# A change to a kernel

A Trainium2 kernel in raw Bass. Each change is traced through the code before it is run; then its result is given, and at the end why.

## The inputs

From the reference program:

~~~python
kernel_name = 'mk_vit_tower_postln_d2_tok_img1024_r4_d6d796'
~~~

The reference program's inputs, by name, type and shape:

~~~text
x: float32 [16, 96, 96, 3]
L0_tok_W_proj: float32 [256, 768]
L0_tok_b_proj: float32 [256]
L0_tok_pos_emb: float32 [36, 256]
L0_attn_Wq: float32 [256, 256]
L0_attn_Wk: float32 [64, 256]
L0_attn_Wv: float32 [64, 256]
L0_attn_W1: float32 [1024, 256]
L0_attn_W2: float32 [256, 1024]
L0_ffn_fast_b: float32 [16, 16]
L0_ffn_w_fc: float32 [1024, 256]
L0_ffn_w_proj: float32 [256, 1024]
L0_ffn_u: float32 [1024, 16]
L0_ffn_v: float32 [16, 256]
L0_ffn_gate: float32 []
L1_attn_Wqkv: float32 [256, 768]
L1_attn_Wout: float32 [256, 256]
L1_ffn_ln_w: float32 [256]
L1_ffn_ln_b: float32 [256]
L1_ffn_router_w: float32 [256, 8]
L1_ffn_gate_w: float32 [8, 256, 512]
L1_ffn_up_w: float32 [8, 256, 512]
L1_ffn_down_w: float32 [8, 512, 256]
L1_ffn_sh_gate: float32 [256, 512]
L1_ffn_sh_up: float32 [256, 512]
L1_ffn_sh_down: float32 [512, 256]
~~~

## The kernel

This version passes the check below. Parts that the changes do not touch are left out, as marked.

~~~python
from contextlib import ExitStack
import numpy as np
import concourse.bass as bass
from concourse import mybir
ALU = mybir.AluOpType
ACT = mybir.ActivationFunctionType
F32 = mybir.dt.float32
F32R = mybir.dt.float32r
BF16 = mybir.dt.bfloat16
I32 = mybir.dt.int32
AX = mybir.AxisListType
P = 128
IMAGES = 16
SEQ = 36
TOK = IMAGES * SEQ
HALF = TOK // 2
PAD = 608
D = 256
DC = D // P
PATCH = 768
PC = PATCH // P
HID = 1024
HC = HID // P
HD = 16
KVW = 4 * HD
# ... lines 26 to 29 left out
EXPERTS = 8
INNER = 512
IC = INNER // P
# ... lines 33 to 35 left out
SLOTS = EXPERTS
STEPS = TOK // PART - 1
assert SLOTS * PART >= TOK - PART
SETS = 4
# ... lines 40 to 44 left out
CONST = {}
# ... lines 46 to 51 left out
def program(nc, patches, w_patch, patch_bias, pos, qkv0, w1, w2, w_fc, w_proj, u, v, fast_b, gate, qkv1, w_out,
            ln_w, ln_b, ln_w_row, ln_b_row, router, experts, shared, consts, out):
    ctx = ExitStack()
    with ctx:
        def sb(name, shape, dt=F32):
            return ctx.enter_context(nc.sbuf_tensor(name, shape, dt))
        def sem(name):
            return ctx.enter_context(nc.semaphore(name))
# ... lines 60 to 74 left out
        pat_sb = under(6, 0, PC, TOK)
# ... lines 76 to 80 left out
        w1_sb = nc.alloc_sbuf_tensor_at("w1_sb", [P, DC, HID], F32, offset=next_place())
# ... lines 82 to 90 left out
        wo_sb = sb("wo_sb", [P, DC, D])
# ... lines 92 to 99 left out
        late = sb("late", [P, 4096])
        osb = late[:, 1536:2560].rearrange("p (n r d) -> p n r d", n=2, r=2)
# ... lines 102 to 105 left out
        oT = sb("oT", [P, DC, TOK])
# ... lines 107 to 125 left out
        t1 = oT[0:RANK, 0, :]
# ... lines 127 to 132 left out
        ident, ones = const("ident"), const("ones")
# ... lines 134 to 136 left out
        smax, srec = sm(32), sm(32)
# ... lines 138 to 146 left out
        yrow = late[:, NT * D:NT * D + SLOTS * D].rearrange("p (a b) -> p a b", a=SLOTS)
        empty = late[:, NT * D + NT * ROW:NT * D + NT * ROW + ROW]
        sflat = soft[:, :, :, :].rearrange("p a b c -> p (a b c)")
        slot_x = sflat[:, 0:SLOTS * ROW].rearrange("p (a b) -> p a b", a=SLOTS)
        xsT = sflat[:, SLOTS * ROW:SLOTS * ROW + 2 * DC * SLOT].rearrange("p (n c t) -> p n c t", n=2, c=DC)
        shmid = big[:, 0:IC * TOK].rearrange("p (a b) -> p a b", a=IC)
        _b = IC * TOK
        mids = big[:, _b:_b + 2 * INNER].rearrange("p (n a) -> p n a", n=2)
        hmT = oT[:, :, :].rearrange("p a b -> p (a b)")[:, 0:2 * INNER].rearrange("p (n c t) -> p n c t", n=2, c=IC)
        lg, gt8, ohot, tmp8 = sm(48), sm(48), sm(48), sm(48)
        half, q4, ratio, here1, here2, ids8 = sm(TH), sm(TH), sm(NT), sm(NT), sm(NT), sm(SLOTS)
# ... lines 158 to 160 left out
        eslot = sm(SLOTS)
        ystats, ymv, yrstd = sm(6), sm(2 * SLOTS), sm(SLOTS)
        posi = sb("posi", [P, NT], I32)
        eint = sb("eint", [P, SLOTS], I32)
        wk = sb("wk", [P, SLOTS * EXPERTS])
        yidx = sb("yidx", [P, SLOTS], I32)
        bidx = sb("bidx", [P, SLOTS], I32)
        ps = ctx.enter_context(nc.psum_tensor("ps", [P, 8, 512], F32))
# ... lines 169 to 175 stand in the diff
        dve_step = sem("dve_step")
        embedded = sem("embedded")
        h_ready = sem("h_ready")
        pads_zero = sem("pads_zero")
        qk_done = sem("qk_done")
        w_grouped = sem("w_grouped")
# ... lines 182 to 188 left out
        k_ready = sem("k_ready")
        k_ready2 = sem("k_ready2")
        s_done = sem("s_done")
        s_sub = sem("s_sub")
        s_exp = sem("s_exp")
        ring_full = sem("ring_full")
# ... lines 195 to 200 stand in the diff
        hi_ready = sem("hi_ready")
        sq_ready = sem("sq_ready")
        x_hi_ready = sem("x_hi_ready")
        x_lo_ready = sem("x_lo_ready")
        t_hi_ready = sem("t_hi_ready")
        t_lo_ready = sem("t_lo_ready")
# ... lines 207 to 209 left out
        mid_ready = sem("mid_ready")
        down_done = sem("down_done")
# ... lines 212 to 241 left out
        slot_ld = [sem(f"slot_ld{s}") for s in range(SLOTS)]
        xs_done, xs_out = sem("xs_done"), sem("xs_out")
        gu_done, th_done, mids_ready = sem("gu_done"), sem("th_done"), sem("mids_ready")
        gated = sem("gated")
        hmT_done, hmT_out = sem("hmT_done"), sem("hmT_out")
# ... lines 247 to 250 left out
        base_ld = [sem(f"base_ld{s}") for s in range(SLOTS)]
# ... lines 252 to 261 left out
        def model(n, H):
            return 4 + 2 * H if n < 2 else 6 * H
        def normed(n, H):
            return 4 + 2 * H if n < 2 else 2 + 2 * H
        def shared_bank(t):
            return (2, 4, 6, 3, 5, 7)[t]
        def up_bank(i, g):
            return (4 if i == 1 else 6 if i % 2 else 0) + g
        def third(H, m):
# ... lines 271 to 276 stand in the diff
            return 3 if n < 2 else 4
        def raw_at(n):
            return 3 * n if n < 2 else 6 + 4 * (n - 2)
        def raw_bank(n, i):
            return (5 + i) if n == 1 else i
        block = ctx.enter_context(nc.Block())
# ... lines 283 to 285 left out
        ring = {}
        for _layer in range(2):
            _steps = [("v", _layer, _s) for _s in range(SETS if _layer else 1)]
            for _s in range(SETS):
                _n = SETS * _layer + _s
# ... lines 291 to 293 left out
            _steps.append(("o", SETS * _layer + SETS - 1))
            for _step in _steps:
                ring[_step] = len(ring)
        def ring_bank(*step):
            return 4 + ring[step] % 2
        def values_at(n):
            return ring[("v", n // SETS, n % SETS if n >= SETS else n // 2)] + 1
        def h_at(stage, H):
            return 4 * stage + 2 * H + 2
        @block.sync
        def _(sp):
            def half_images(H, j):
# ... lines 306 to 314 stand in the diff
            for j in range(3):
                half_images(1, j)
            sp.dma_start(cst[:], consts).then_inc(L["consts"], 16)
            for dst, src in ((u_sb[:], u), (v_sb[:], v), (fb_sb[:], fast_b),
                             (gate_sb[:], gate), (lnw[:], ln_w), (lnb[:], ln_b), (router_sb[:], router)):
                sp.dma_start(dst, src).then_inc(L["small"], 16)
            sp.dma_start(fc_nat, w_fc).then_inc(L["fc"], 16)
            sp.dma_start(w1_sb[:], w1).then_inc(L["w1"], 16)
            sp.wait_ge(o_done, SETS)
            sp.dma_start(w2_sb[:], w2).then_inc(L["w2"], 16)
            sp.dma_start(proj_nat, w_proj).then_inc(L["proj"], 16)
            sp.dma_start(qkv1_sb[:], qkv1).then_inc(L["qkv1"], 16)
            sp.dma_start(wo_sb[:], w_out).then_inc(L["wo"], 16)
            for e in (0, 1, None, 2, 6, 7, 3, 4, 5):
                if e is None:
                    sp.wait_ge(tern_done, 4)
                    sp.dma_start(sh[:], shared).then_inc(L["shared"], 16)
                    continue
                if e == 2:
                    sp.wait_ge(down_done, 8)
                if e == 3:
                    sp.wait_ge(o_done, 2 * SETS)
                sp.dma_start(ex[:, e * EW:(e + 1) * EW], experts[e]).then_inc(in_ex[e], 16)
            sp.wait_ge(zero_ready, 2)
            for s in range(SLOTS):
                sp.dma_start(slot_in[s * SLOT:(s + 1) * SLOT, :], empty).then_inc(slots_zero, 16)
            sp.wait_ge(scattered, 16 * NT)
            for s in range(SLOTS):
                sp.dma_start(slot_x[:, s, :], slot_in[s * SLOT:(s + 1) * SLOT, :]).then_inc(slot_ld[s], 16)
            for H in range(2):
                sp.wait_ge(base_ready, TH * H + TH)
                sp.dma_start(base_rows[H * HALF:(H + 1) * HALF, :].rearrange("(t p) d -> p t d", p=TILE),
                             tm[0:TILE, TH * H:TH * H + TH, :]).then_inc(base_out, 16)
            sp.wait_ge(y_st[0], 16 * (SLOTS // 2))
            sp.wait_ge(y_st[1], 16 * (SLOTS // 2))
        @block.gpsimd
        def _(pool):
# ... lines 352 to 360 left out
            for hh in range(2):
                nc.gpsimd.memset(v17[64 * hh:64 * hh + 64, :, :, hh:16:2, HD:HD + 1].rearrange(
                    "p q r h d -> p (q r) h d"), 1.0).then_inc(v_ones, 1)
                pool.wait_ge(v_ones, hh + 1)
            pool.wait_ge(L["consts"], 16)
            nc.gpsimd.tensor_copy(mask_bf[:, 0:P], ident).then_inc(mask_ready, 1)
# ... lines 367 to 373 left out
            pool.wait_ge(o_done, SETS)
            nc.gpsimd.memset(fb4[:, :, :], 0.0).then_inc(fb_zero, 1)
            pool.wait_ge(fb_zero, 1)
            pool.wait_ge(L["small"], 16 * 7)
            nc.gpsimd.tensor_copy(fb4[:, :, 0:RANK],
                                  fb_sb[:, :].unsqueeze(1).to_broadcast([RANK, 4, RANK])).then_inc(fb_ready, 1)
# ... lines 380 to 382 left out
            for i in range(2 * HC):
                pool.wait_ge(relu_ready, i + 1)
                if i >= 4:
                    pool.wait_ge(mid_ready, 2 * HC + i - 3)
                nc.gpsimd.tensor_tensor(squares[:, i % 4, :], relus[:, i % 4, :], relus[:, i % 4, :],
                                        ALU.mult).then_inc(sq_ready, 1)
            rsqrt(2)
            pool.wait_ge(up_done, 4 * HC)
            pool.wait_ge(mid_ready, 4 * HC)
            nc.gpsimd.memset(vflat[:, 0:512], 0.0).then_inc(v_again, 1)
            pool.wait_ge(v_again, 1)
            for hh in range(2):
                nc.gpsimd.memset(v17[64 * hh:64 * hh + 64, 0, 0:2, hh:16:2, HD:HD + 1], 1.0).then_inc(v_ones, 1)
                pool.wait_ge(v_ones, hh + 3)
            rsqrt(3)
            pool.wait_ge(down_done, 8)
# ... lines 399 to 412 left out
            pool.wait_ge(o_done, 2 * SETS)
# ... lines 414 to 416 left out
            pool.wait_ge(ring_full, ring[("o", 2 * SETS - 1)] + 1)
# ... lines 418 to 422 left out
            pool.wait_ge(slots_zero, 16 * SLOTS)
# ... lines 424 to 432 left out
            pool.wait_ge(slots_zero, 16 * SLOTS)
# ... lines 434 to 446 left out
        def _(act):
# ... lines 448 to 453 left out
            def v_in_grouped(H):
                if H == 0:
                    act.wait_ge(v_ones, 2)
                act.wait_ge(ring_full, ring[("v", 0, H)] + 1)
# ... lines 458 to 464 left out
                last.then_inc(ring_free, 1)
            def v_in(s):
                if s == 0:
                    act.wait_ge(v_ones, 4)
                act.wait_ge(ring_full, ring[("v", 1, s)] + 1)
# ... lines 470 to 475 left out
                last.then_inc(ring_free, 1)
            def softmax_exp(n):
                for h in range(2):
                    act.wait_ge(s_sub, 2 * n + h + 1)
                    x = soft[:, n % 2, 16 * h:16 * h + 16, 0:SEQ]
                    nc.scalar.activation(x, x, ACT.Exp).then_inc(s_exp, 1)
            def weights_in(n):
                for r in range(4):
                    act.wait_ge(ring_full, ring[("p", n, r)] + 1)
# ... lines 485 to 487 left out
                    nc.scalar.activation(pT[:, 4 * r:4 * r + 4, :, :], src, ACT.Copy).then_inc(ring_free, 1)
            def heads_out(n):
                s = n % SETS
                act.wait_ge(ring_full, ring[("o", n)] + 1)
                nc.scalar.activation(oT[:, :, s * 4 * SEQ:(s + 1) * 4 * SEQ].rearrange("p c (b i) -> p c b i", i=SEQ),
                                     bank(ring_bank("o", n)).rearrange("p (c b i) -> p c b i", c=DC, b=4)[:, :, :, 0:SEQ],
                                     ACT.Copy).then_inc(ring_free, 1)
# ... lines 495 to 499 left out
            def first_tanh(i):
                act.wait_ge(up_done, i + 1)
# ... lines 502 to 537 left out
            for k in range(PC):
                act.dma_start(wp_sb[:, k, :], w_patch[:, k, :]).then_inc(L[f"wp{k}"], 16)
            act.dma_start(qkv0_sb, qkv0).then_inc(L["qkv0"], 16)
            act.wait_ge(L["qkv0"], 16)
            for i, at in enumerate((0, 32, D)):
                src = qkv0_sb[:, :, at - at % D:at - at % D + D].rearrange("p k (g h) -> p k g h", g=4)
                nc.scalar.activation(qk0_sb[:, :, i * P:(i + 1) * P].rearrange("p k (g h) -> p k g h", g=4),
                                     src[:, :, :, at % D:at % D + 32], ACT.Copy).then_inc(w_grouped, 1)
# ... lines 546 to 551 left out
            def ternary_out(r):
# ... lines 553 to 557 left out
                nc.scalar.activation(dst, bank(r % 4), ACT.Copy).then_inc(tern_out, 1)
            def x_high(H):
                for m in range(2):
                    act.wait_ge(fm_done, 2 * H + m + 1)
                    nc.scalar.activation(x_hi[:, m, cols(H)], ps[:, 4 + 2 * H + m, 0:HALF],
                                         ACT.Copy).then_inc(x_hi_ready, 1)
            for r in range(2):
                act.wait_ge(u_done, r + 1)
                nc.scalar.activation(uT[:, r * 512:(r + 1) * 512], bank(r), ACT.Copy).then_inc(u_out, 1)
# ... lines 567 to 571 left out
            def low_rank(H):
                act.wait_ge(t_done, 2 * H + 1)
                nc.scalar.activation(t1[:, cols(H)], ps[0:RANK, 4 + 2 * H, 0:HALF], ACT.Copy).then_inc(t1_ready, 1)
            def high_part(H):
                act.wait_ge(t_done, 2 * H + 2)
                nc.scalar.activation(t4[:, cols(H)], ps[:, 5 + 2 * H, 0:HALF], ACT.Copy).then_inc(t_hi_ready, 1)
# ... lines 578 to 580 left out
            for i in range(2 * HC):
                act.wait_ge(up_done, 2 * HC + i + 1)
# ... lines 583 to 587 left out
                nc.scalar.activation(r_hi[:, i % HC, cols(i // HC)], relus[:, i % 4, :],
# ... lines 589 to 594 left out
            heads_out(2 * SETS - 1)
            def shared_tanh(i):
                act.wait_ge(up_done, 4 * HC + 2 * i + 1)
                nc.scalar.activation(shmid[:, i % IC, cols(i // IC)], ps[:, up_bank(i, 0), 0:HALF], ACT.Tanh,
                                     scale=0.5).then_inc(sh_act, 1)
            def experts_rows(pair):
                act.wait_ge(xe_done, pair + 1)
                for t in (2 * pair, 2 * pair + 1):
                    nc.scalar.activation(xe[0:TILE, t, 0:D], ps[0:TILE, xe_bank(t), (t % 2) * D:(t % 2) * D + D],
                                         ACT.Copy, scale=score[0:TILE, t:t + 1]).then_inc(xe_ready, 1)
# ... lines 605 to 611 left out
            for i in range(2, 2 * IC):
                shared_tanh(i)
            def tokens_out(s):
# ... lines 615 to 617 left out
                nc.scalar.activation(xsT[:, s % 2, :, :], bank(0)[:, 0:2 * SLOT].rearrange("p (c t) -> p c t", c=DC),
                                     ACT.Copy).then_inc(xs_out, 1)
            def gate_tanh(s):
                act.wait_ge(gu_done, s + 1)
                if s >= 2:
                    act.wait_ge(hmT_done, s - 1)
                nc.scalar.activation(mids[:, s % 2, :], bank(1 + 2 * (s % 2)), ACT.Tanh, scale=0.5).then_inc(th_done, 1)
            tokens_out(0)
# ... lines 626 to 636 stand in the diff
                    tokens_out(s + 2)
        @block.vector
        def _(dve):
            chain = [0]
            def link(ins):
                chain[0] += 1
                ins.then_inc(dve_step, 1)
                dve.wait_ge(dve_step, chain[0])
            V = nc.vector
            def embedding(H, m):
                dve.wait_ge(embedded, 2 * H + m + 1)
                V.scalar_tensor_tensor(
                    hT[:, m, cols(H)].rearrange("p (b t) -> p b t", t=SEQ),
                    ps[:, 4 + 2 * H + m, 0:HALF].rearrange("p (b t) -> p b t", t=SEQ), pbias[:, m:m + 1],
                    pos_sb[:, m, :].unsqueeze(1).to_broadcast([P, 8, SEQ]), ALU.add, ALU.add).then_inc(h_ready, 1)
            V.memset(blank[:], 0.0).then_inc(blank_zero, 1)
            dve.wait_ge(L["bias"], 32)
            embedding(0, 0)
            embedding(0, 1)
            def ternary_scale(nat, half, nhalf, scale, name):
                dve.wait_ge(L[name], 16)
                link(V.tensor_reduce(scale, nat, AX.X, ALU.add, apply_absolute_value=True))
                link(V.tensor_scalar(scale, scale, 1.0 / nat.shape[2], 1e-5, ALU.mult, ALU.max))
                V.tensor_scalar(half, scale, 0.5, None, ALU.mult)
                link(V.tensor_scalar(nhalf, scale, -0.5, None, ALU.mult))
            def ternary(nat, half, nhalf, b, scratch_read):
                n = nat.shape[2]
                at = (b % 2) * n if n < HID else 0
                scratch = below[:, at:at + n]
# ... lines 666 to 671 left out
            def rope_swap(n):
# ... lines 673 to 677 left out
                V.stream_shuffle(swp[:, 0:w], raws[n % 2][:, 0:w],
                                 [(i // HD) * HD + (i + HD // 2) % HD for i in range(32)]).then_inc(swapped, 1)
            def rope_sin(n):
                dve.wait_ge(swapped, n + 1)
                dve.wait_ge(L["consts"], 16)
                a = chunks_of(n) * 8
                s4 = swp[:, 0:a * SEQ].rearrange("p (a t) -> p a t", t=SEQ)
                V.tensor_tensor(s4, s4, const("sin").unsqueeze(1).to_broadcast([P, a, SEQ]),
                                ALU.mult).then_inc(sin_done, 1)
            def rope_cos(n):
                a = chunks_of(n) * 8
                r4 = raws[n % 2][:, 0:a * SEQ].rearrange("p (a t) -> p a t", t=SEQ)
                V.tensor_tensor(r4, r4, const("cos").unsqueeze(1).to_broadcast([P, a, SEQ]),
                                ALU.mult).then_inc(cos_done, 1)
            def rope_add(n):
# ... lines 693 to 697 left out
                V.tensor_tensor(k, k, swp[:, 2 * HALF:w], ALU.add).then_inc(k_roped, 1)
                if n == 2:
                    dve.wait_ge(down_done, 8)
                V.tensor_tensor(qT[:, :, cols(n % 2)], raw[:, 0:2 * HALF].rearrange("p (a t) -> p a t", a=2),
                                swp[:, 0:2 * HALF].rearrange("p (a t) -> p a t", a=2), ALU.add).then_inc(roped, 1)
                dve.wait_ge(k_roped, n + 1)
            def rope_k(layer, H):
                c = DC if layer else 1
                V.tensor_scalar(k2[:, 0:c, 0, cols(H)], keys(layer, H), const("odd")[:, 0:1], None,
                                ALU.mult).then_inc(k_ready, 1)
            def scores_max(n):
# ... lines 709 to 711 left out
                if n >= 2:
                    dve.wait_ge(ring_full, ring[("p", n - 2, 3)] + 1)
                if n == 0:
                    dve.wait_ge(vb_zero, 2)
                for h in range(2):
                    part = slice(16 * h, 16 * h + 16)
                    V.tensor_tensor(soft[:, n % 2, part, 0:SEQ].rearrange("p (g h) j -> p g h j", g=2),
                                    ps[:, 2 * h:2 * h + 2, 0:8 * SEQ].rearrange("p g (h j) -> p g h j", j=SEQ),
                                    smax[:, part].rearrange("p (g h) -> p g h", g=2).unsqueeze(3).to_broadcast(
                                        [P, 2, 8, SEQ]), ALU.subtract).then_inc(s_sub, 1)
            def scores_norm(n):
                o17 = ps[:, 6:8, 0:16 * (HD + 1)].rearrange("p r (h d) -> p r h d", d=HD + 1)
                dve.wait_ge(o_done, n + 1)
# ... lines 725 to 733 stand in the diff
                rope_sin(n)
                if layer == 0:
                    embedding(1, 0)
                rope_cos(n)
                rope_add(n)
                rope_k(layer, 0)
# ... lines 740 to 773 left out
            def first_gate(i):
                dve.wait_ge(up_act, i + 1)
                m = mid[:, i % HC, cols(i // HC)]
                V.scalar_tensor_tensor(m, m, 1.0, ps[:, i % 4, 0:HALF], ALU.add, ALU.mult).then_inc(mid_ready, 1)
            def residual(n, H, scale=None):
                for m in range(2):
                    dve.wait_ge(down_done, 4 * n + 2 * H + m + 1)
                    s = 1.0 if scale is None else scale(m)
                    V.scalar_tensor_tensor(xT[:, m, cols(H)], ps[:, model(n, H) + m, 0:HALF], s, hT[:, m, cols(H)],
                                           ALU.mult, ALU.add).then_inc(x_ready, 1)
            def moments(src, n, twice=False):
# ... lines 785 to 793 left out
                V.tensor_scalar(veps[0:TILE, :], mv[0:TILE, 1:2 * TH:2], EPS, None, ALU.add).then_inc(var_ready, 1)
# ... lines 795 to 812 left out
            def moments_twice(H):
# ... lines 814 to 821 left out
                V.scalar_tensor_tensor(q4[0:TILE, :], veps2[0:TILE, :], 4.0, veps[0:TILE, :], ALU.mult,
                                       ALU.mult).then_inc(q4_ready, 1)
            def norm_twice(H):
                dve.wait_ge(o_done, 2 * SETS)
# ... lines 826 to 830 left out
            def feature_major(n, H):
                for m in range(2):
                    dve.wait_ge(fm_done, 4 * n + 2 * H + m + 1)
                    V.tensor_copy(hT[:, m, cols(H)], ps[:, 4 + 2 * H + m, 0:HALF]).then_inc(h_ready, 1)
            def x_low(H):
                for m in range(2):
                    dve.wait_ge(x_hi_ready, 2 * H + m + 1)
                    V.tensor_tensor(x_lo[:, m, cols(H)], ps[:, 4 + 2 * H + m, 0:HALF],
                                    x_hi[:, m, cols(H)].bitcast(F32), ALU.subtract).then_inc(x_lo_ready, 1)
# ... lines 840 to 845 left out
            def square_low(i):
# ... lines 847 to 849 left out
                V.tensor_tensor(r_lo[r], squares[:, i % 4, :], r_hi[r].bitcast(F32),
                                ALU.subtract).then_inc(mid_ready, 1)
            attention(0)
            dve.wait_ge(L["small"], 16 * 7)
# ... lines 854 to 865 left out
            whole = u_sb[:, :, :].unsqueeze(2).to_broadcast(B4)
            u_hi, u_lo = u4[:, :, 0:2, 0:RANK].bitcast(F32R), u4[:, :, 2:4, 0:RANK].bitcast(F32R)
            link(V.tensor_copy(u_hi, whole))
            V.tensor_tensor(u_lo, whole, u4[:, :, 0:2, 0:RANK], ALU.subtract).then_inc(u_ready, 1)
# ... lines 870 to 892 left out
            def shared_gate(i):
# ... lines 894 to 896 left out
                dve.wait_ge(up_done, 4 * HC + 2 * i + 2)
                V.scalar_tensor_tensor(m, m, 0.5, ps[:, up_bank(i, 1), 0:HALF], ALU.mult,
                                       ALU.mult).then_inc(mid_ready, 1)
            def experts_input(H):
                for m in range(2):
                    dve.wait_ge(fm_done, 8 + 2 * H + m + 1)
                    V.tensor_scalar(hT[:, m, cols(H)], ps[:, third(H, m), 0:HALF], lnw[:, m:m + 1],
                                    lnb[:, m:m + 1], ALU.mult, ALU.add).then_inc(h_ready, 1)
# ... lines 905 to 928 left out
            V.tensor_scalar(score[0:TILE, :], score[0:TILE, :], 1.0, 0.5, ALU.add, ALU.mult).then_inc(score_ready, 1)
# ... lines 930 to 946 left out
            link(V.tensor_tensor(w6, rank[0:TILE, :].unsqueeze(2).to_broadcast([TILE, NT, STEPS]),
                                 const("steps")[0:TILE, :].unsqueeze(1).to_broadcast([TILE, NT, STEPS]), ALU.is_ge))
            V.tensor_tensor(here1[0:TILE, :], here1[0:TILE, :], rank[0:TILE, :], ALU.add)
            link(V.tensor_reduce(npart[0:TILE, :], w6, AX.X, ALU.add))
            V.scalar_tensor_tensor(first[0:TILE, :], first[0:TILE, :], float(SLOT), here2[0:TILE, :], ALU.mult,
                                   ALU.subtract)
            link(V.scalar_tensor_tensor(posf[0:TILE, :], npart[0:TILE, :], float(PART), here1[0:TILE, :], ALU.mult,
                                        ALU.add))
            link(V.scalar_tensor_tensor(first[0:TILE, :], npart[0:TILE, :], 1.0, first[0:TILE, :], ALU.min, ALU.mult))
            V.tensor_tensor(posi[0:TILE, :], posf[0:TILE, :], first[0:TILE, :], ALU.add).then_inc(pos_ready, 1)
            link(V.tensor_tensor(send, sstart, nslot, ALU.add))
            ws = wk[:, :].rearrange("p (s e) -> p s e", e=EXPERTS)
            link(V.tensor_tensor(ws, const("slot").unsqueeze(2).to_broadcast([P, SLOTS, EXPERTS]),
                                 send.unsqueeze(1).to_broadcast([P, SLOTS, EXPERTS]), ALU.is_ge))
            link(V.tensor_reduce(eslot, ws, AX.X, ALU.add))
            V.tensor_scalar(eint[:, :], eslot, float(EXPERTS - 1), None, ALU.min).then_inc(pos_ready, 1)
            for i in range(2, 2 * IC):
                shared_gate(i)
            def base(t):
                dve.wait_ge(shdown_done, t + 1)
                V.scalar_tensor_tensor(tm[0:TILE, t, :], xn[0:TILE, t, :], ratio[0:TILE, t:t + 1],
                                       ps[0:TILE, shared_bank(t), 0:D], ALU.mult, ALU.add).then_inc(base_ready, 1)
# ... lines 969 to 971 left out
            def slot_rows():
                for s in range(SLOTS):
                    dve.wait_ge(slot_ld[s], 16)
                back = slot_x[:, :, D:ROW].rearrange("p s o -> p (s o)")
                link(V.scalar_tensor_tensor(ids8, back, float(TOK), const("slot"), ALU.is_ge, ALU.mult))
                V.tensor_scalar(bidx[:, :], back, float(TOK - 1), None, ALU.min)
                V.scalar_tensor_tensor(yidx[:, :], ids8, float(SLOT), back, ALU.mult,
                                       ALU.add).then_inc(yidx_ready, 1)
            def slot_norm(s):
# ... lines 981 to 983 left out
                V.tensor_tensor(y, bank(6)[:, 0:D], y, ALU.add).then_inc(y_sum, 1)
# ... lines 985 to 987 left out
                var = ymv[:, 2 * s + 1:2 * s + 2]
                V.tensor_scalar(var, var, EPS, None, ALU.add).then_inc(y_var, 1)
                dve.wait_ge(y_rstd, s + 1)
                V.tensor_scalar(y, y, ymv[:, 2 * s:2 * s + 1], yrstd[:, s:s + 1], ALU.subtract,
                                ALU.mult).then_inc(y_fin, 1)
            slot_rows()
# ... lines 994 to 1002 stand in the diff
        @block.tensor
        def _(pe):
# ... lines 1005 to 1011 stand in the diff
                    last.then_inc(embedded, 1)
            def keep_warm(n, into):
# ... lines 1014 to 1020 stand in the diff
            for k in range(2):
                embed(1, 0, k)
            def second_half():
                for k in range(2, PC):
                    embed(1, 0, k)
                for k in range(PC):
                    embed(1, 1, k)
            def projections(layer, H, w, stage):
# ... lines 1029 to 1034 left out
                for i in range(chunks_of(n)):
                    for k in range(DC):
                        last = mm(ps[:, raw_bank(n, i), 0:HALF], w[:, k, i * P:(i + 1) * P], hT[:, k, cols(H)],
                                  start=(k == 0), stop=(k == DC - 1))
                    last.then_inc(qk_done, 1)
            def grouped_values(w, H):
                into = ring_place("v", 0, H)
                for b in range(8 * H, 8 * H + 8):
                    at = (b // 2 - 4 * H) * KVW
                    for k in range(DC):
                        last = mm(ps[64 * (b % 2):64 * (b % 2) + SEQ, into, at:at + KVW],
# ... lines 1046 to 1048 left out
            def ring_place(*step):
                if ring[step] >= 2:
                    pe.wait_ge(ring_free, ring[step] - 1)
                return ring_bank(*step)
            def set_values(s):
                into = ring_place("v", 1, s)
                for r in range(2):
                    for q in range(2):
                        b = 4 * s + 2 * r + q
                        for k in range(DC):
                            last = mm(ps[64 * q:64 * q + SEQ, into, r * D:(r + 1) * D],
                                      hT[:, k, SEQ * b:SEQ * b + SEQ], qkv1_sb[:, k, 2 * D:3 * D],
                                      start=(k == 0), stop=(k == DC - 1))
# ... lines 1062 to 1070 stand in the diff
                    for c in range(DC):
                        for q in range(2):
                            b = 4 * s + 2 * r + q
                            at = (2 * r + c) * 2 * SEQ
                            for g in range(4):
                                rows = slice(32 * g, 32 * g + 32)
                                last = mm(ps[64 * q:64 * q + SEQ, g, at:at + 2 * SEQ],
                                          qT[rows, c, SEQ * b:SEQ * b + SEQ],
                                          k2[rows, c if n >= SETS else 0, :, SEQ * b:SEQ * b + SEQ],
                                          start=False, stop=(r == 1 and c == 1))
                last.then_inc(s_done, 1)
            def weights(n):
                for r in range(4):
                    into = bank(ring_place("p", n, r))
                    pe.wait_ge(s_exp, 2 * n + 1 + r // 2)
                    for j in range(4):
                        t = 4 * r + j
                        last = tr(into[:, j * P:(j + 1) * P],
                                  soft[:, n % 2, 2 * t:2 * t + 2, :].rearrange("p a b -> p (a b)"), ident)
# ... lines 1090 to 1102 stand in the diff
                                at = (2 * t + q) * SEQ
                                last = mm(ps[64 * q:64 * q + 64, 6 + r, h * (HD + 1):(h + 2) * (HD + 1)],
                                          pflat[:, at:at + 64], v17[:, q, 2 * s + r, h:h + 2, :],
# ... lines 1106 to 1114 stand in the diff
                last.then_inc(ring_full, 1)
            def attention(layer, w, stage, between, before_last, in_last=None):
                n0 = SETS * layer
                projections(layer, 0, w, stage)
                if layer == 0:
                    grouped_values(qkv0_sb, 0)
                between()
# ... lines 1122 to 1161 left out
            def down(n, H, w, src, depth, wait, chunks=(0, 1)):
                for m in chunks:
                    for k in range(depth):
                        if m == 0:
                            wait(k)
                        last = mm(ps[:, model(n, H) + m, 0:HALF], w[:, k, m * P:(m + 1) * P], src[:, k, cols(H)],
                                  start=(k == 0), stop=(k == depth - 1))
                    last.then_inc(down_done, 1)
            def token_major(n, H):
                pe.wait_ge(x_ready, 4 * n + 2 * H + 2)
                for t in range(TH):
                    for m in range(2):
                        at = (t % 2) * D + m * P
                        last = tr(ps[0:TILE, model(n, H) + t // 2, at:at + P],
                                  xT[:, m, H * HALF + t * TILE:H * HALF + (t + 1) * TILE], ident)
                last.then_inc(tm_done, 1)
            def back(n, H, src):
                for m in range(2):
                    for t in range(TH):
                        last = tr(ps[:, third(H, m) if n == 2 else normed(n, H) + m, t * TILE:(t + 1) * TILE],
                                  src[0:TILE, TH * H + t, m * P:(m + 1) * P], ident[0:TILE, 0:TILE])
                    last.then_inc(fm_done, 1)
            pe.wait_ge(L["qkv0"], 16)
            def first_up(i):
                H, m = i // HC, i % HC
                if i >= 4:
                    pe.wait_ge(mid_ready, i - 3)
                for k in range(DC):
                    last = mm(ps[:, i % 4, 0:HALF], w1_sb[:, k, m * P:(m + 1) * P], oT[:, k, cols(H)],
                              start=(k == 0), stop=(k == DC - 1))
                last.then_inc(up_done, 1)
            def first_chunks():
                pe.wait_ge(L["w1"], 16)
                pe.wait_ge(ring_free, ring[("o", 1)] + 1)
                pe.wait_ge(s_sub, 2 * SETS)
                for i in range(4):
                    first_up(i)
            attention(0, qk0_sb, 0, second_half, first_chunks)
# ... lines 1200 to 1207 stand in the diff
            down(0, 1, w2_sb, mid, HC, lambda k: pe.wait_ge(mid_ready, HC + k + 1), chunks=(0,))
            token_major(0, 0)
            down(0, 1, w2_sb, mid, HC, lambda k: None, chunks=(1,))
            pe.wait_ge(u_ready, 1)
            for r in range(2):
                for j in range(4):
                    last = tr(bank(r)[:, j * P:(j + 1) * P], u4[:, 4 * r + j, :, :].rearrange("p g r -> p (g r)"),
                              ident)
                last.then_inc(u_done, 1)
            def transpose_ternary(r):
# ... lines 1218 to 1222 left out
                for j in range(4):
# ... lines 1224 to 1229 left out
                    last = tr(ps[:, r % 4, j * P:(j + 1) * P], src, ident)
# ... lines 1231 to 1238 left out
            def low_rank(H):
                pe.wait_ge(h_ready, h_at(1, H))
                pe.wait_ge(x_lo_ready, 2 * H + 2)
                for k in range(DC):
                    last = mm(ps[0:RANK, 4 + 2 * H, 0:HALF], v_sb[:, k, :], hT[:, k, cols(H)], start=(k == 0),
                              stop=(k == 1))
                last.then_inc(t_done, 1)
            def mixed(H):
                pe.wait_ge(fb_ready, 1)
                pe.wait_ge(t1_ready, H + 1)
                mm(ps[:, 5 + 2 * H, 0:HALF], fb4[:, :, :].rearrange("p g r -> p (g r)"), t1[:, cols(H)], start=True,
# ... lines 1250 to 1260 left out
            def u_part(i):
                m, H = i % HC, i // HC
                pe.wait_ge(t_lo_ready, 2 * H + 2)
                mm(ps[:, i % 4, 0:HALF], uT[:, m * P:(m + 1) * P], t4[:, cols(H)], start=False,
                   stop=True).then_inc(up_done, 1)
            def down_part(H, k):
                pe.wait_ge(mid_ready, (2 + H) * HC + k + 1)
                for m in range(DC):
                    for x in (r_hi, r_lo):
                        last = mm(ps[:, 4 + 2 * H + m, 0:HALF], projT[:, k, m * P:(m + 1) * P], x[:, k, cols(H)],
                                  start=(k == 0 and x is r_hi), stop=(k == HC - 1 and x is r_lo))
                    if k == HC - 1:
                        last.then_inc(down_done, 1)
# ... lines 1274 to 1305 left out
                back(1, 1, tm)
            pe.wait_ge(L["qkv1"], 16)
            def first_half_out():
                pe.wait_ge(L["wo"], 16)
                pe.wait_ge(ring_free, ring[("o", SETS + 1)] + 1)
                pe.wait_ge(s_sub, 4 * SETS)
# ... lines 1312 to 1319 stand in the diff
            def shared_up(i):
                H, m = i // IC, i % IC
                pe.wait_ge(h_ready, h_at(3, H))
                if i >= 2:
                    pe.wait_ge(mid_ready, 4 * HC + i - 1)
                for g, at in ((0, GATE0), (1, UP0)):
                    for k in range(DC):
                        last = mm(ps[:, up_bank(i, g), 0:HALF],
                                  sh[:, at + k * INNER + m * P:at + k * INNER + (m + 1) * P], hT[:, k, cols(H)],
                                  start=(k == 0), stop=(k == DC - 1))
                    last.then_inc(up_done, 1)
            def shared_down(t):
                for k in range(IC):
                    last = mm(ps[0:TILE, shared_bank(t), 0:D], shmid[:, k, t * TILE:(t + 1) * TILE],
                              sh[:, DOWN0 + k * D:DOWN0 + (k + 1) * D], start=(k == 0), stop=(k == IC - 1))
                last.then_inc(shdown_done, 1)
            def route(H):
                pe.wait_ge(h_ready, h_at(3, H))
                for t in range(TH * H, TH * H + TH):
                    for k in range(DC):
                        last = mm(ps[0:TILE, 3, t * EXPERTS:(t + 1) * EXPERTS], hT[:, k, t * TILE:(t + 1) * TILE],
                                  router_sb[:, k, :], start=(k == 0), stop=(k == DC - 1))
                last.then_inc(route_done, 1)
            def rows_back(pair):
                for t in (2 * pair, 2 * pair + 1):
                    for m in range(DC):
                        at = (t % 2) * D + m * P
                        last = tr(ps[0:TILE, xe_bank(t), at:at + P], hT[:, m, t * TILE:(t + 1) * TILE], ident)
                last.then_inc(xe_done, 1)
            route(0)
            pe.wait_ge(L["shared"], 16)
# ... lines 1351 to 1357 left out
            pe.wait_ge(mid_ready, 4 * HC + 2)
            rows_back(1)
            pe.wait_ge(ohot_ready, 1)
            for e in range(NT):
                mm(ps[:, 5, NT * EXPERTS:(NT + 1) * EXPERTS], ones[0:TILE, :], ohot[0:TILE, e * EXPERTS:(e + 1) * EXPERTS],
                   start=(e == 0), stop=(e == NT - 1))
            mm(ps[0:TILE, 5, 0:NT * EXPERTS], const("tri")[0:TILE, :], ohot[0:TILE, :], start=True, stop=False)
            for d in range(1, NT):
                last = mm(ps[0:TILE, 5, d * EXPERTS:NT * EXPERTS], ones[0:TILE, 0:TILE],
# ... lines 1367 to 1369 left out
            for i in range(3, 2 * IC):
                shared_up(i)
            pe.wait_ge(xe_ready, NT)
            pe.wait_ge(mid_ready, 4 * HC + IC)
# ... lines 1374 to 1376 left out
            pe.wait_ge(mid_ready, 4 * HC + 2 * IC)
# ... lines 1378 to 1381 left out
            expert = [None] * SLOTS
            def slot_tokens(s):
                pe.wait_ge(slot_ld[s], 16)
                if s:
                    pe.wait_ge(xs_out, s)
                for c in range(DC):
                    last = tr(bank(0)[:, c * P:(c + 1) * P], slot_x[:, s, c * P:(c + 1) * P], ident)
                last.then_inc(xs_done, 1)
            def slot_up(s, part):
                steps = [(g, at, k) for g, at in ((0, GATE0), (1, UP0)) for k in range(DC)]
                if part == 0:
                    expert[s] = pe.value_load(eint[0:1, s:s + 1], min_val=0, max_val=EXPERTS - 1)
                    pe.wait_ge(xs_out, s + 1)
                    if s >= 2:
                        pe.wait_ge(mids_ready, s - 1)
# ... lines 1397 to 1399 left out
                for g, at, k in steps:
                    into, begin = bank(1 + 2 * (s % 2) + g), at + k * INNER
                    mm(into[0:PART, :], xsT[:, s % 2, k, 0:PART], ex[:, bass.ds(expert[s] * EW + begin, INNER)],
                       start=(k == 0), stop=(k == DC - 1))
                    last = mm(into[PART:SLOT, :], xsT[:, s % 2, k, PART:SLOT],
                              ex[:, s * EW + begin:s * EW + begin + INNER], start=(k == 0), stop=(k == DC - 1))
# ... lines 1406 to 1422 stand in the diff
                    last = mm(bank(6)[PART:SLOT, 0:D], hmT[:, s % 2, k, PART:SLOT],
                              ex[:, s * EW + begin:s * EW + begin + D], start=(k == 0), stop=(k == IC - 1))
                last.then_inc(y_done, 1)
# ... lines 1426 to 1435 stand in the diff
                slot_middle(s)
                if s + 1 < SLOTS:
                    slot_up(s + 1, 1)
                if s + 2 < SLOTS:
                    slot_tokens(s + 2)
                slot_down(s)
def chunked(w):
    return np.ascontiguousarray(w.reshape(w.shape[0] // P, P, w.shape[1]).transpose(1, 0, 2))
def constants():
    c = np.zeros((P, CONSTS), np.float32)
    def put(name, a):
        at, n = CONST[name]
        c[:, at:at + n] = a
    p = np.arange(P)[:, None]
    freq = (np.float32(1.0) / np.float32(10000.0) ** (np.arange(0, HD, 2, dtype=np.float32) / np.float32(HD)))
    ang = np.arange(SEQ, dtype=np.float32)[None, :] * freq[p[:, 0] % (HD // 2)][:, None]
    put("ident", np.eye(P))
    put("cos", np.cos(ang))
    put("sin", np.sin(ang) * np.where(p % HD < HD // 2, -1.0, 1.0))
    put("odd", (p // HD % 2 == np.arange(2)[None, :]))
# ... lines 1456 to 1460 left out
    put("slot", np.arange(SLOTS)[None, :])
# ... lines 1462 to 1464 left out
def kernel(x, L0_tok_W_proj, L0_tok_b_proj, L0_tok_pos_emb, L0_attn_Wq, L0_attn_Wk, L0_attn_Wv, L0_attn_W1,
# ... lines 1466 to 1472 left out
    def heads(w):
        return np.repeat(a(w).reshape(4, HD, D), 4, axis=0).reshape(D, D).T
# ... lines 1475 to 1477 left out
    rows = {
        "patches": ims,
# ... lines 1480 to 1513 left out
~~~

## The check

Each version is built for the chip and then run in the instruction-level simulator with its race detector on. The run must end, and the outputs must be finite and agree with the reference within bounds. A version can fail by a data race, a semaphore race, a deadlock, NaN or inf, wrong values, a read of memory that it has not written, or a refusal by the build. The simulator fills memory that was never written with NaN and refuses most reads of bytes that still belong to an earlier tile. The race detector takes semaphore waits and drains, with what follows from them, as order. Queue order serves between TensorE's matmuls and transposes, except in the row-tile case below; on another engine it does not order a compute instruction's write after an earlier compute instruction's read, whatever the distance. It also counts as data races, when nothing orders them, two engines on one PSUM bank and 32-partition quadrant, reads included; two matmuls from different row tiles of one tiling mode into one bank and quadrant; and two Pool instructions in which different Q7 cores both read or both write the same 16 partitions, the cores being counted from each operand's start partition. A wait on an engine's compute instruction covers its earlier compute instructions. Most reads of SBUF or PSUM bytes last written under another tensor's name are refused, padding included.

## Change 1, to the kernel above

~~~diff
--- before.py
+++ after.py
@@ -169,7 +169,7 @@
         def bank(i):
             return ps[:, i, :]
         L = {n: sem("in_" + n) for n in (
-            "patches0", "patches1", "patches2", "patches3", "patches4", "patches5", "patches6", "wp0", "wp1", "wp2",
+            "patches0", "patches1", "patches2", "patches3", "patches4", "patches5", "wp0", "wp1", "wp2",
             "wp3", "wp4", "wp5", "bias", "small", "consts", "qkv0",
             "w1", "w2", "fc", "proj", "qkv1", "wo", "shared")}
         in_ex = [sem(f"in_ex{e}") for e in range(EXPERTS)]
@@ -195,6 +195,7 @@
         ring_free = sem("ring_free")
         o_done = sem("o_done")
         o_norm = sem("o_norm")
+        o_half = sem("o_half")
         up_done = sem("up_done")
         up_act = sem("up_act")
         relu_ready = sem("relu_ready")
@@ -271,6 +272,10 @@
             return 2 + m if H == 0 else (2, 6)[m]
         def xe_bank(t):
             return (2, 4, 3)[t // 2]
+        def halves(s):
+            return 2 if s == SLOTS - 1 else 1
+        def middle_bank(part):
+            return 0 if part else 5
         def cols(H):
             return slice(H * HALF, (H + 1) * HALF)
         def chunks_of(n):
@@ -306,9 +311,7 @@
                 sp.dma_start(pat_sb[:, 2 * j:2 * j + 2, cols(H)],
                              patches[2 * j:2 * j + 2, :, cols(H)].rearrange("k p t -> p k t")
                              ).then_inc(L[f"patches{3 * H + j}"], 16)
-            for c in range(2):
-                sp.dma_start(pat_sb[:, c, cols(0)], patches[c, :, cols(0)]).then_inc(L["patches6" if c else "patches0"], 16)
-            for j in range(1, 3):
+            for j in range(3):
                 half_images(0, j)
             sp.dma_start(pbias[:], patch_bias).then_inc(L["bias"], 16)
             sp.dma_start(pos_sb[:], pos).then_inc(L["bias"], 16)
@@ -626,11 +629,14 @@
             gate_tanh(0)
             tokens_out(1)
             for s in range(SLOTS):
-                act.wait_ge(hmT_done, s + 1)
                 if s >= 2:
                     act.wait_ge(y_done, s - 1)
-                nc.scalar.activation(hmT[:, s % 2, :, :], bank(5).rearrange("p (c t) -> p c t", c=IC),
-                                     ACT.Copy).then_inc(hmT_out, 1)
+                n = IC // halves(s)
+                for part in range(halves(s)):
+                    act.wait_ge(hmT_done, s + part + 1)
+                    nc.scalar.activation(hmT[:, s % 2, part * n:(part + 1) * n, :],
+                                         bank(middle_bank(part))[:, 0:n * P].rearrange("p (c t) -> p c t", c=n),
+                                         ACT.Copy).then_inc(hmT_out, 1)
                 if s + 1 < SLOTS:
                     gate_tanh(s + 1)
                 if s + 2 < SLOTS:
@@ -725,9 +731,13 @@
                 link(V.reciprocal(srec.rearrange("p (r h) -> p r h", r=2).unsqueeze(3), o17[:, :, :, HD:HD + 1]))
                 if n >= 2:
                     dve.wait_ge(ring_full, ring[("o", n - 2)] + 1)
-                V.tensor_tensor(osb[:, n % 2, :, :].rearrange("p r (h d) -> p r h d", d=HD), o17[:, :, :, 0:HD],
-                                srec.rearrange("p (r h) -> p r h", r=2).unsqueeze(3).to_broadcast([P, 2, 16, HD]),
-                                ALU.mult).then_inc(o_norm, 1)
+                whole = srec.rearrange("p (r h) -> p r h", r=2).unsqueeze(3).to_broadcast([P, 2, 16, HD])
+                into = osb[:, n % 2, :, :].rearrange("p r (h d) -> p r h d", d=HD)
+                if n == 2 * SETS - 1:
+                    V.tensor_tensor(into[:, 0], o17[:, 0, :, 0:HD], whole[:, 0], ALU.mult).then_inc(o_half, 1)
+                    V.tensor_tensor(into[:, 1], o17[:, 1, :, 0:HD], whole[:, 1], ALU.mult).then_inc(o_norm, 1)
+                else:
+                    V.tensor_tensor(into, o17[:, :, :, 0:HD], whole, ALU.mult).then_inc(o_norm, 1)
             def attention(layer):
                 n, n0 = 2 * layer, SETS * layer
                 rope_swap(n)
@@ -994,9 +1004,13 @@
             for s in range(SLOTS):
                 dve.wait_ge(th_done, s + 1)
                 h = mids[:, s % 2, :]
-                V.scalar_tensor_tensor(h, h, 1.0, bank(1 + 2 * (s % 2)), ALU.add, ALU.mult).then_inc(gated, 1)
-                dve.wait_ge(gated, s + 1)
-                V.scalar_tensor_tensor(h, h, 0.5, bank(2 + 2 * (s % 2)), ALU.mult, ALU.mult).then_inc(mids_ready, 1)
+                for part in range(halves(s)):
+                    at = slice(part * INNER // halves(s), (part + 1) * INNER // halves(s))
+                    V.scalar_tensor_tensor(h[:, at], h[:, at], 1.0, bank(1 + 2 * (s % 2))[:, at], ALU.add,
+                                           ALU.mult).then_inc(gated, 1)
+                    dve.wait_ge(gated, s + part + 1)
+                    V.scalar_tensor_tensor(h[:, at], h[:, at], 0.5, bank(2 + 2 * (s % 2))[:, at], ALU.mult,
+                                           ALU.mult).then_inc(mids_ready, 1)
                 if s:
                     slot_norm(s - 1)
             slot_norm(SLOTS - 1)
@@ -1005,7 +1019,7 @@
             mm, tr = nc.tensor.matmul, nc.tensor.transpose
             def embed(H, m, k):
                 pe.wait_ge(L[f"wp{k}"], 16)
-                pe.wait_ge(L["patches6" if H == 0 and k == 1 else f"patches{3 * H + k // 2}"], 16)
+                pe.wait_ge(L[f"patches{3 * H + k // 2}"], 16)
                 last = mm(ps[:, 4 + 2 * H + m, 0:HALF], wp_sb[:, k, m * P:(m + 1) * P], pat_sb[:, k, cols(H)],
                           start=(k == 0), stop=(k == PC - 1))
                 if k == PC - 1:
@@ -1014,7 +1028,7 @@
                 for j in range(n):
                     mm(bank(into), blank[:, 0:P], blank[:], start=True, stop=True)
             pe.wait_ge(blank_zero, 1)
-            keep_warm(7, 0)
+            keep_warm(8, 0)
             for k in range(PC):
                 for m in range(DC):
                     embed(0, m, k)
@@ -1062,9 +1076,9 @@
                 last.then_inc(ring_full, 1)
             def scores(n):
                 s = n % SETS
-                if n % SETS:
-                    pe.wait_ge(s_sub, 2 * n)
                 for g in range(4):
+                    if n % SETS and g % 2 == 0:
+                        pe.wait_ge(s_sub, 2 * n - 1 + g // 2)
                     mm(ps[:, g, 0:8 * SEQ], mask_bf[:, 0:P],
                        mask_bf[:, P:P + SEQ].unsqueeze(1).to_broadcast([P, 8, SEQ]), start=True, stop=False)
                 for r in range(2):
@@ -1090,13 +1104,13 @@
                     last.then_inc(ring_full, 1)
             def values(n):
                 s = n % SETS
-                pe.wait_ge(ring_free, max(ring[("p", n, 3)] + 1, values_at(n)))
                 pe.wait_ge(p_pad, 1)
                 if n:
                     pe.wait_ge(o_norm, n)
-                for r in range(2):
-                    for c in range(DC):
-                        for g in range(4):
+                for g in range(4):
+                    pe.wait_ge(ring_free, max(ring[("p", n, g)] + 1, values_at(n)))
+                    for r in range(2):
+                        for c in range(DC):
                             t = 4 * g + 2 * r + c
                             h = 8 * c + 2 * g if n >= SETS else 4 * g + 2 * c
                             for q in range(2):
@@ -1106,9 +1120,12 @@
                                           start=True, stop=True)
                 last.then_inc(o_done, 1)
             def heads(n):
-                pe.wait_ge(o_norm, n + 1)
                 into = bank(ring_place("o", n))
                 for r in range(2):
+                    if n == 2 * SETS - 1 and r == 0:
+                        pe.wait_ge(o_half, 1)
+                    else:
+                        pe.wait_ge(o_norm, n + 1)
                     for c in range(DC):
                         at = c * 2 * P + r * P
                         last = tr(into[:, at:at + P], osb[:, n % 2, r, c * P:(c + 1) * P], ident)
@@ -1200,8 +1217,16 @@
             for i in range(4, HC):
                 first_up(i)
             heads(SETS - 1)
-            pe.wait_ge(ring_free, ring[("o", SETS - 1)] + 1)
-            for i in range(HC, 2 * HC):
+            pe.wait_ge(mid_ready, HC - 2)
+            for s in range(2, SETS):
+                pe.wait_ge(ring_free, ring[("o", s)] + 1)
+                for m in range(2):
+                    for k in range(DC):
+                        last = mm(ps[:, m, (s - 2) * 4 * SEQ:(s - 1) * 4 * SEQ], w1_sb[:, k, m * P:(m + 1) * P],
+                                  oT[:, k, s * 4 * SEQ:(s + 1) * 4 * SEQ], start=(k == 0), stop=(k == DC - 1))
+                    if s == SETS - 1:
+                        last.then_inc(up_done, 1)
+            for i in range(HC + 2, 2 * HC):
                 first_up(i)
             pe.wait_ge(L["w2"], 16)
             down(0, 0, w2_sb, mid, HC, lambda k: pe.wait_ge(mid_ready, k + 1))
@@ -1312,8 +1337,15 @@
                 down(2, 0, wo_sb, oT, DC, lambda k: None)
             attention(1, qkv1_sb, 2, second_half_back, first_half_out, lambda: token_major(2, 0))
             heads(2 * SETS - 1)
-            pe.wait_ge(ring_free, ring[("o", 2 * SETS - 1)] + 1)
-            down(2, 1, wo_sb, oT, DC, lambda k: None)
+            for s in range(2, SETS):
+                pe.wait_ge(ring_free, ring[("o", SETS + s)] + 1)
+                of = slice((s - 2) * 4 * SEQ, (s - 1) * 4 * SEQ)
+                for m in range(DC):
+                    for k in range(DC):
+                        last = mm(ps[:, model(2, 1) + m, of], wo_sb[:, k, m * P:(m + 1) * P],
+                                  oT[:, k, s * 4 * SEQ:(s + 1) * 4 * SEQ], start=(k == 0), stop=(k == DC - 1))
+                    if s == SETS - 1:
+                        last.then_inc(down_done, 1)
             pe.wait_ge(xn_ready, 1)
             back(2, 0, xn)
             token_major(2, 1)
@@ -1406,17 +1438,21 @@
                 if part:
                     last.then_inc(gu_done, 1)
             def slot_middle(s):
-                pe.wait_ge(mids_ready, s + 1)
                 if s:
                     pe.wait_ge(hmT_out, s)
-                for c in range(IC):
-                    last = tr(bank(5)[:, c * P:(c + 1) * P], mids[:, s % 2, c * P:(c + 1) * P], ident)
-                last.then_inc(hmT_done, 1)
+                n = IC // halves(s)
+                for part in range(halves(s)):
+                    pe.wait_ge(mids_ready, s + part + 1)
+                    for c in range(n):
+                        at = (part * n + c) * P
+                        last = tr(bank(middle_bank(part))[:, c * P:(c + 1) * P], mids[:, s % 2, at:at + P], ident)
+                    last.then_inc(hmT_done, 1)
             def slot_down(s):
-                pe.wait_ge(hmT_out, s + 1)
                 if s:
                     pe.wait_ge(y_sum, s)
                 for k in range(IC):
+                    if k % (IC // halves(s)) == 0:
+                        pe.wait_ge(hmT_out, s + 1 + k // (IC // halves(s)))
                     begin = DOWN0 + k * D
                     mm(bank(6)[0:PART, 0:D], hmT[:, s % 2, k, 0:PART], ex[:, bass.ds(expert[s] * EW + begin, D)],
                        start=(k == 0), stop=(k == IC - 1))
@@ -1426,10 +1462,10 @@
             slot_tokens(0)
             shared_down(NT - 1)
             pe.wait_ge(base_ready, NT - 2)
+            slot_tokens(1)
             slot_up(0, 0)
             slot_up(0, 1)
             pe.wait_ge(base_ready, NT)
-            slot_tokens(1)
             for s in range(SLOTS):
                 if s + 1 < SLOTS:
                     slot_up(s + 1, 0)
~~~

### Trace

1. The hunks in order.
 - Semaphore "patches6" goes and `o_half` is added.
 - Helpers `halves(s)` (2 only for s=7) and `middle_bank(part)` (5 or 0) appear.
 - sync: the first patch pair becomes one DMA on patches0.
 - ACT: the copy of `hmT` is split for s=7.
 - DVE: the last normalisation into `osb` is split on `o_half`/`o_norm`; the gating of `mids` is split for s=7.
 - PE: `embed` waits, `keep_warm(8, 0)`, `scores` waits per bank pair, `values` with g outermost and one `ring_free` wait per g, `heads` waits per r, chunks 8 and 9 of the first up-projection by set, `down(2, 1)` by set, `slot_middle`, `slot_down`, and `slot_tokens(1)` earlier.

2. Patches. `half_images(0, 0)` loads k=0,1 and adds 16 to patches0. `embed(0, m, 0)` and `embed(0, m, 1)` both wait on `patches{0}` at 16. k=2,3 use patches1 and k=4,5 patches2; H=1 uses 3 to 5. One increment of 16 meets each wait. The eighth warm-up matmul writes bank 0 from `blank`, as the seven before it do, behind `blank_zero`.

3. `scores(n)`. Does the mask matmul overwrite scores still being read? `scores_max(n-1)` subtracts h=0 from banks 0:2 as increment 2(n-1)+1 = 2n-1, and h=1 from banks 2:4 as 2n. At n=1, g=0 waits for 1 and g=2 for 2; at n=7, 13 and 14. The PE enters banks 0,1 while DVE may read 2,3, which are other banks. The score matmuls come after the g=2 wait, so all four banks are free. A wait on the subtract also covers earlier DVE instructions. This closes.

4. `values(n)`, waits. Before, one line waited for `ring[("p", n, 3)] + 1`, hence all four copies into `pT`. Now g waits only for `ring[("p", n, g)] + 1` (or `values_at(n)` if larger). ACT writes `pT[:, 4 * r:4 * r + 4, :, :]` per r, and t = 4g+2r+c stays in 4g..4g+3. By tile index alone the pairing fits.

5. Does the operand stay in those tiles? It is `pflat[:, at:at + 64]` with `at = (2 * t + q) * SEQ` and SEQ=36. Blocks are 36 columns wide but 64 are read, so each read takes 28 columns of the next block. Group g owns columns 288g to 288g+287.
 - g=0, t=3, q=1: at=252, read 252..315, of which 288..315 belong to g=1.
 - g=1, t=7, q=1: at=540, read 540..603, of which 576..603 belong to g=2.
 - g=2, t=11, q=1: at=828, read 828..891, of which 864..891 belong to g=3.
 - g=3, t=15, q=1: at=1116, read 1116..1179, past 1152; this tail agrees with the wait on `p_pad`.
 The allocation of `pT` and `pflat` is left out, but the stride 36, the 16 tiles by 2 and the pad wait agree with a flat view.

6. Is the next group's copy already ordered by another wait? In `weights(n)`, `ring_place("p", n, r)` waits for `ring_free >= ring - 1`. If the four p steps are consecutive, r=3 has waited for copies through p1. So g=0's overread of group 1 is covered. If `("o", n-1)` is placed between, its `ring_place` waits through p2, which covers g=1's overread. Nothing there reaches p3, which needs a ring step at least two places after it.

7. Could such a step exist? The lines that build the order between p steps are left out. In layer 1 all four v steps stand at the head of `_steps`, so after p3 of n=7 only `("o", 6)` can be between it and `values(7)`; `("o", 7)` follows `values(7)`, since `heads(7)` needs its output. `values_at(7)` is the layer's v3 index plus one, below the p indices. So the g=2 wait admits ACT still writing `pT[:, 12:16]`. `o_norm >= n` is a DVE signal about the earlier set, and `s_exp` is incremented before the transpose whose result ACT then copies. Neither covers the copy p3. If `token_major(2, 0)` comes between, its `x_ready` wait is about DVE residual output and does not stand for that copy either. The printed lines leave the overlap open.

8. Consequence. At n=7, g=2, the t=11, q=1 matmuls read columns 864..891 while ACT's copy for r=3 writes columns 864..1151. PE and ACT are independent streams ordered only by semaphores; the architecture overview of the Trainium skill calls unsynced concurrent access to the same memory a real hazard. The polluted results land in output partitions 64q+36..64q+63, unused by the 36 tokens, so values may stay right, but the accesses are unordered. At n=0 the same columns could be unwritten if the left-out order allows it; the race is the broader form.

9. Output side of `values`: each matmul has `start=True, stop=True` and its own columns of its 64 partitions in banks 6,7. Reordering alters no accumulation.

10. `heads` and `osb`. For n=7 `o_half` is 1 after r=0 and `o_norm` 8 after r=1; the PE waits for each before reading that r. The ring bank is 4 or 5 and DVE reads 7. Shapes are [P,16,16] on both sides.

11. First up-projection. `mid_ready >= 6` frees banks 0 and 1 (chunks 4 and 5). Columns 0:144 and 144:288 are filled from `oT` 288:432 and 432:576, each group complete before the next. `up_done` rises twice, as before. The split `down(2, 1)` writes banks 6,7 after `heads(7)` waited for `o_norm` 8, with two increments.

12. Expert tail, s=7. `gated`, `mids_ready`, `hmT_done` and `hmT_out` reach 8 and 9, and every wait asks for 8 then 9. Bank 0 is free, because `slot_up(7, 0)` waited for `xs_out` 8. `slot_down(7)` waits at k=0 for 8 and k=2 for 9. For s<7 the counts are unchanged.

13. `slot_tokens(1)` earlier: it waits for `xs_out` 1 from `tokens_out(0)`, which does not need `gu_done`. ACT then takes `gate_tanh(0)`, fed by `slot_up(0)`. No cycle.

14. Weighing. The waits elsewhere close. The fault is the 64-column operand in `values`: group 2 reads 28 columns of group 3's `pT` with only group 2's copy awaited. It recurs across sets and should be reported as an unordered PE read against an ACT write. An unwritten read in the first set is a lesser possibility. The forecast is a data race.

Verdict before the run: it fails with a data race (chance of passing: 7 in 100).

### Result

The version failed with a data race.

~~~text
RaceCondition: Single-core race (core 0)
READ(late) without proper synchronization with prior op WRITE(late) which is Activation instruction #26, but this READ is only synchronized with Activation instructions through #25.
Prior Instruction I-376 : ACT Activation wait:S[ring_full]>=4 out=[dt.float32@late_set+3136:[[4096, 128], [1, 288]]] in=[dt.float32@ps_set+2560:[[4096, 128], [64, 8], [1, 36]], 0, 1, 0] func=ActivationFunctionType.Copy  update:S[ring_free]++1
Current Instruction I-1715 :  PE Matmult out=[dt.float32@ps_set+265830:[[4096, 64], [1, 34]]] in=[dt.float32@ex_set+16630:[[24576, 128], [1, 34]], dt.float32@late_set+3100:[[4096, 128], [1, 64]]] start_tensor_calc=True stop_tensor_calc=True tile_size=(128, 64) tile_position=(0, 64) 
~~~

## Trying a fix

Step 5 found it: `late_set+3100` is 2560 + 540, its t=7, q=1 operand in `values(0)` (g=1, r=1, c=1). Columns 3136 to 3163 belong to group 2, whose copy I-376 waits `ring_full` 4. Group g must await copy g+1 too; g=3 has `p_pad`.

~~~diff
--- before.py
+++ after.py
@@ -1109,5 +1109,5 @@
                     pe.wait_ge(o_norm, n)
                 for g in range(4):
-                    pe.wait_ge(ring_free, max(ring[("p", n, g)] + 1, values_at(n)))
+                    pe.wait_ge(ring_free, max(ring[("p", n, min(g + 1, 3))] + 1, values_at(n)))
                     for r in range(2):
                         for c in range(DC):
~~~

Groups 0, 1 and 2 now await the copy their last 28 columns reach into; group 3 keeps its own wait. All four `weights` steps precede `values`, so the stronger waits ask for nothing later than the single wait of the kernel before the change, and no cycle arises. No count or space changes. The remaining risk is a hidden fault in the other hunks, whose printed waits and bank uses appear to close. Chance of passing: 86 in 100.

The patched version passed the check.

The run confirms that the awaited copies close the reported race; the patched version was not run on a chip. The patch cures it with more order than needed: only the q=1 matmul of t=4g+3 crosses, yet all of group g waits, and groups 2 and 3 now wait alike. A wait just before that tile would keep the given-up overlap. The lines that put all `weights` steps before `values` are left out, but the kernel before the change already waited there for p3's copy, and it passed. No run tested the other hunks alone.

## Why change 1 failed

A read needs every copy whose columns it touches, not only the copy of the tiles it is named after. That follows from `pflat[:, at:at + 64]` over blocks of 36 columns. Before the change the single wait for p3's copy stood ahead of all of the matmuls and so covered every tail that enters another group; the pad columns behind group 3 have `p_pad`.

The race is real on a chip, where only semaphores order PE and ACT. Whether results suffer is unclear: the extra columns reach output partitions outside the 36 tokens (not run).

The trace in hindsight. Steps 4 to 8 decided it, step 5 above all, which lists the reported read. Step 14 put the weight on group 2 reading group 3; the reported pair is group 1 reading group 2 at n=0. Step 6 covered that pair only "If `("o", n-1)` is placed between"; at n=0 there is no earlier `("o", ...)` step, and the PE waits reach 3 where 4 is needed.

Step 12 is false in "every wait asks for 8 then 9": `slot_middle(7)` waits for `hmT_out` 7, which is harmless.

Steps 5 to 7 leaned on left-out lines for the layout of `pT` and the ring order. The message bears out the read of 64 columns and puts p2 at index 3; the patched version passed with the next group's copy awaited.

To carry over. When one wait for a whole buffer is split into waits per part, compute the full extent of every read, padding columns included, and check that each read comes after the waits for all of the parts that it enters. Trace the first trip separately, since waits on earlier sets are absent there.
